# Gated recurrent attention between two mixture-of-experts feed-forward half-steps

A Trainium2 kernel in Tile, and a series of changes to it. Each change is traced through the code, then its result is given.

The kernel keeps all activations `x_t` in SBUF and runs a routed feed-forward stage, four chunks of gated recurrent attention, and a second routed feed-forward stage over four batches. Large matmuls use `mm3`, which multiplies F32R high and low parts made by `split`; Scalar does activations and high parts, Vector does scans, norms and most low parts, GpSimd does weight low parts and gating products. Transposed features `X` and switch weights share the four `big` slots, weights and hidden tiles share 14 `w` slots, working tiles share 29 `sp` slots, and PSUM is divided into 5 `mm` and 3 `aux` banks. Tile derives all semaphores from the reads and writes, and a tile whose tag is full waits at its first write until an earlier tile of that tag has had its last access.

## The inputs

The reference program's inputs, by name, type and shape:

~~~text
L0_attn_x: float32 [4, 512, 512]
L0_attn_w_in: float32 [2560, 512]
L0_attn_w_out: float32 [512, 512]
L0_ffn_switch_w: float32 [8, 262144]
L0_ffn_switch_b: float32 [8]
L0_ffn_w1: float32 [8, 32, 32]
L0_ffn_b1: float32 [8, 32]
L0_ffn_w2: float32 [8, 32, 32]
L0_ffn_b2: float32 [8, 32]
L0_ffn_w3: float32 [512, 512]
L0_ffn_b3: float32 [512]
~~~

## The kernel

This version passes the check below.

~~~python
from contextlib import ExitStack
import concourse.bass as bass
import concourse.tile as tile
from concourse import mybir
from concourse.masks import make_identity
from concourse._compat import with_exitstack
F32 = mybir.dt.float32
F32R = mybir.dt.float32r
I32 = mybir.dt.int32
AF = mybir.ActivationFunctionType
ALU = mybir.AluOpType
AX = mybir.AxisListType
P = 128
B, S, D = 4, 512, 512
H = 16
HD = D // H
DR = 16
E = 8
NST = S // P
NKC = D // P
CHUNK = 64
LN_EPS = 1e-5
RMS_EPS = 1.1920928955078125e-07
PMIN = 1e-6
RSQRT_SEED = float(0x5F3759DF)
NSET = 2
@with_exitstack
def kernel_body(
    ctx: ExitStack,
    tc: tile.TileContext,
    x: bass.AP,
    w_in: bass.AP,
    w_out: bass.AP,
    switch_w: bass.AP,
    switch_b: bass.AP,
    w1e: bass.AP,
    w2e: bass.AP,
    b12e: bass.AP,
    w3: bass.AP,
    b3: bass.AP,
    out: bass.AP,
):
    nc = tc.nc
    const = ctx.enter_context(tc.tile_pool(name="const", bufs=1))
    big = ctx.enter_context(tc.tile_pool(name="big", bufs=4))
    wts = ctx.enter_context(tc.tile_pool(name="wts", bufs=14))
    stg = ctx.enter_context(tc.tile_pool(name="stg", bufs=2))
    sp = ctx.enter_context(tc.tile_pool(name="sp", bufs=29))
    small = ctx.enter_context(tc.tile_pool(name="small", bufs=2))
    ps_mm = ctx.enter_context(tc.tile_pool(name="ps_mm", bufs=5, space=bass.MemoryType.PSUM))
    ps_aux = ctx.enter_context(tc.tile_pool(name="ps_aux", bufs=3, space=bass.MemoryType.PSUM))
    def mm_bank(name):
        return ps_mm.tile([P, 512], F32, tag="mm", name=name)
    def aux_bank(name):
        return ps_aux.tile([P, 512], F32, tag="aux", name=name)
    def slot(name, dtype=F32):
        return sp.tile([P, 512], dtype, tag="s", name=name)
    x_t = {}
    NPC = D // (2 * HD)
    def load_sw(stage, st):
        t = big.tile([P, NPC, E * 2 * HD], F32, tag="big", name=f"sw{stage}_{st}")
        for i in range(0, NPC, 2):
            nc.sync.dma_start(t[:, i : i + 2, :], switch_w[st, :, i : i + 2, :])
        return t.rearrange("p i (e d) -> p i e d", e=E)
    def load_x(st):
        for b in range(B):
            t = const.tile([P, D], F32, tag=f"x{st}_{b}", name=f"x{st}_{b}")
            nc.sync.dma_start(t, x[b, st * P : (st + 1) * P, :])
            x_t[b, st] = t
    sw1 = []
    for xs in ((0,), (1, 2), (3,), ()):
        for st in xs:
            load_x(st)
        sw1.append(load_sw(1, len(sw1)))
    swb = const.tile([P, E], F32, tag="swb", name="swb")
    nc.scalar.dma_start(swb, switch_b.partition_broadcast(P))
    hb3 = const.tile([P, D], F32, tag="hb3", name="hb3")
    nc.scalar.dma_start(hb3, b3.partition_broadcast(P))
    w1_t = const.tile([P, HD, E], F32, tag="w1_t", name="w1_t")
    w2_t = const.tile([P, HD, E], F32, tag="w2_t", name="w2_t")
    b12_t = const.tile([P, 2, E], F32, tag="b12_t", name="b12_t")
    for j in range(4):
        r = slice(j * HD, (j + 1) * HD)
        nc.scalar.dma_start(w1_t[r], w1e)
        nc.scalar.dma_start(w2_t[r], w2e)
        nc.scalar.dma_start(b12_t[r], b12e)
    ident = const.tile([P, P], F32, tag="ident", name="ident")
    make_identity(nc, ident)
    ones = const.tile([P, P], F32, tag="ones", name="ones")
    nc.gpsimd.memset(ones, 1.0)
    rms_eps = const.tile([P, 1], F32, tag="rms_eps", name="rms_eps")
    nc.gpsimd.memset(rms_eps, RMS_EPS)
    two = const.tile([P, 1], F32, tag="two", name="two")
    nc.gpsimd.memset(two, 2.0)
    lower = const.tile([P, E, E], F32, tag="lower", name="lower")
    nc.gpsimd.memset(lower, 1.0)
    nc.gpsimd.affine_select(
        out=lower,
        in_=lower,
        pattern=[[1, E], [-1, E]],
        compare_op=ALU.is_gt,
        fill=0.0,
        base=0,
        channel_multiplier=0,
    )
    diag = const.tile([P, DR], F32, tag="diag", name="diag")
    nc.vector.tensor_reduce(
        diag, ident.rearrange("p (j d i) -> p d j i", d=DR, i=2), AX.XY, ALU.add
    )
    head = const.tile([P, 4], F32, tag="head", name="head")
    nc.vector.tensor_reduce(head, ident.rearrange("p (j d) -> p j d", d=HD), AX.X, ALU.add)
    pair = const.tile([P, 2], F32, tag="pair", name="pair")
    nc.vector.tensor_add(pair, head[:, 0:2], head[:, 2:4])
    batch = {n: const.tile([P, n], F32, tag=f"batch{n}", name=f"batch{n}") for n in (2, 4)}
    rows = ident.rearrange("p (a d i) -> p a i d", a=2, i=2)
    for a in range(2):
        nc.vector.tensor_reduce(batch[4][:, 2 * a : 2 * a + 2], rows[:, a], AX.X, ALU.add)
    nc.vector.tensor_add(batch[2], batch[4][:, 0:2], batch[4][:, 2:4])
    hm = const.tile([P, 4, 8], F32, tag="hm", name="hm")
    nc.vector.tensor_scalar(
        hm, head.unsqueeze(2).to_broadcast([P, 4, 8]), 1.0 / HD, None, ALU.mult
    )
    spread = const.tile([P, B, 4, HD], F32R, tag="spread", name="spread")
    for b in range(B):
        nc.vector.tensor_copy(
            spread[:, b],
            ident[:, b * HD : (b + 1) * HD]
            .rearrange("p (j r) -> p j r", r=8)[:, :, 0:1]
            .to_broadcast([P, 4, HD]),
        )
    nc.gpsimd.tensor_scalar(hb3, hb3, 0.5, None, ALU.mult)
    bds = []
    for i in range(NSET):
        hi = const.tile([P, 2, P], F32R, tag=f"bdh{i}", name=f"bdh{i}")
        lo = const.tile([P, 2, P], F32R, tag=f"bdl{i}", name=f"bdl{i}")
        w2d = const.tile([P, 2, HD], F32, tag=f"bd2{i}", name=f"bd2{i}")
        for t in (hi, lo, w2d):
            nc.gpsimd.memset(t.bitcast(F32) if t.dtype == F32R else t, 0.0)
        bds.append((hi, lo, w2d))
    def split(src, hi, lo, lo_engine):
        nc.scalar.copy(hi, src)
        lo_engine.tensor_tensor(lo, src, hi, ALU.subtract)
    def load_split(src, name):
        f = stg.tile([P, 512], F32, tag="stg", name=f"{name}_f")
        nc.sync.dma_start(f, src)
        hi = wts.tile([P, 512], F32R, tag="w", name=f"{name}_h")
        lo = wts.tile([P, 512], F32R, tag="w", name=f"{name}_l")
        split(f, hi, lo, nc.gpsimd)
        return hi, lo
    def mm3(ps, a, b, first, last):
        (ah, al), (bh, bl) = a, b
        nc.tensor.matmul(ps, lhsT=ah, rhs=bh, start=first, stop=False)
        nc.tensor.matmul(ps, lhsT=ah, rhs=bl, start=False, stop=False)
        nc.tensor.matmul(ps, lhsT=al, rhs=bh, start=False, stop=last)
    class Norm:
        def __init__(self, srcs, name):
            self.srcs = srcs
            self.r, self.nb = layer_norm(srcs, name)
        def apply(self, i, out, cols=slice(None)):
            nc.scalar.activation(
                out,
                self.srcs[i][:, cols],
                AF.Identity,
                bias=self.nb[:, i : i + 1],
                scale=self.r[:, i : i + 1],
            )
    def layer_norm(srcs, name):
        mv = small.tile([P, 4, 2], F32, tag="mv", name=f"mv_{name}")
        for i, src in enumerate(srcs):
            stats = small.tile([P, nc.vector.BN_STATS_DIM], F32, tag="stats", name=f"st_{name}_{i}")
            nc.vector.bn_stats(stats, src)
            nc.vector.bn_aggr(mv[:, i, :], stats)
        v = small.tile([P, 4], F32, tag="ln_v", name=f"v_{name}")
        nc.vector.tensor_scalar(v, mv[:, :, 1], LN_EPS, None, ALU.add)
        r = small.tile([P, 4], F32, tag="ln_r", name=f"r_{name}")
        nc.vector.tensor_scalar(
            r.bitcast(I32), v.bitcast(I32), -0.5, RSQRT_SEED, ALU.mult, ALU.add
        )
        t = small.tile([P, 4], F32, tag="ln_t", name=f"t_{name}")
        for _ in range(3):
            nc.vector.tensor_mul(t, r, r)
            nc.vector.scalar_tensor_tensor(t, t, -0.5, v, ALU.mult, ALU.mult)
            nc.vector.scalar_tensor_tensor(r, t, 1.5, r, ALU.add, ALU.mult)
        nb = small.tile([P, 4], F32, tag="ln_n", name=f"n_{name}")
        nc.vector.scalar_tensor_tensor(nb, mv[:, :, 0], -1.0, r, ALU.mult, ALU.mult)
        return r, nb
    class Features:
        def __init__(self, xls, name, keep):
            self.xls, self.name, self.keep = xls, name, keep
            self.X = big.tile([P, 2, NKC, S], F32R, tag="big", name=f"X_{name}")
            self.kept = []
        def chunk(self, kc):
            tp = aux_bank(f"tp_{self.name}_{kc}")
            for st in range(NST):
                nc.tensor.transpose(
                    tp[:, st * P : (st + 1) * P], self.xls(st, kc), ident
                )
            split(tp, self.X[:, 0, kc, :], self.X[:, 1, kc, :], nc.vector)
            if self.keep:
                xf = slot(f"xf_{self.name}_{kc}")
                nc.scalar.copy(xf, tp)
                self.kept.append(xf)
        def part(self, kc):
            return self.X[:, 0, kc, :], self.X[:, 1, kc, :]
    class Router:
        def __init__(self, stage, bs):
            self.stage, self.bs = stage, bs
            self.acc = mm_bank(f"acc{stage}")
        def tokens(self, st, sw):
            pairs = self.bs[::2]
            ng = 4 // len(pairs)
            n = D // DR // ng
            for gg in range(n):
                for q in range(4):
                    g = gg * ng + q % ng
                    half, gh = divmod(g, D // DR // 2)
                    sub = D // DR // NPC
                    nc.tensor.matmul(
                        self.acc[q * HD : (q + 1) * HD, : E * DR],
                        lhsT=xp[pairs[q // ng], st, half][:, gh * HD : (gh + 1) * HD],
                        rhs=sw[:, g // sub, :, g % sub * DR : (g % sub + 1) * DR],
                        start=(st == 0 and gg == 0),
                        stop=(st == NST - 1 and gg == n - 1),
                    )
        def finish(self):
            return select(self.stage, self.bs, self.acc)
    def select(stage, bs, acc):
        nb = len(bs)
        block = batch[nb]
        picked = slot(f"picked{stage}")[:, : E * DR].rearrange("p (e d) -> p e d", d=DR)
        nc.vector.tensor_mul(
            picked,
            acc[:, : E * DR].rearrange("p (e d) -> p e d", d=DR),
            diag.unsqueeze(1).to_broadcast([P, E, DR]),
        )
        part = small.tile([P, E], F32, tag="part", name=f"part{stage}")
        nc.vector.tensor_reduce(part, picked, AX.X, ALU.add)
        partb = small.tile([P, nb, E], F32, tag="partb", name=f"partb{stage}")
        nc.vector.tensor_mul(
            partb,
            part.unsqueeze(1).to_broadcast([P, nb, E]),
            block.unsqueeze(2).to_broadcast([P, nb, E]),
        )
        lg = aux_bank(f"lg{stage}")
        nc.tensor.matmul(
            lg[:, : nb * E],
            lhsT=ones,
            rhs=partb.rearrange("p b e -> p (b e)"),
            start=True,
            stop=True,
        )
        probs = small.tile([P, nb, E], F32, tag="probs", name=f"probs{stage}")
        nc.vector.tensor_add(
            probs,
            lg[:, : nb * E].rearrange("p (b e) -> p b e", e=E),
            swb.unsqueeze(1).to_broadcast([P, nb, E]),
        )
        red = small.tile([P, nb], F32, tag="red", name=f"max{stage}")
        nc.vector.tensor_reduce(red, probs, AX.X, ALU.max)
        nc.vector.tensor_sub(probs, probs, red.unsqueeze(2).to_broadcast([P, nb, E]))
        nc.scalar.activation(probs, probs, AF.Exp)
        rsum = small.tile([P, nb], F32, tag="red", name=f"sum{stage}")
        nc.vector.tensor_reduce(rsum, probs, AX.X, ALU.add)
        nc.vector.reciprocal(rsum, rsum)
        nc.vector.tensor_mul(probs, probs, rsum.unsqueeze(2).to_broadcast([P, nb, E]))
        before = small.tile([P, nb, E, E], F32, tag="before", bufs=1, name=f"before{stage}")
        tied = small.tile([P, nb, E, E], F32, tag="tied", bufs=1, name=f"tied{stage}")
        rank = small.tile([P, nb, E], F32, tag="rank", name=f"rank{stage}")
        other = probs.unsqueeze(2).to_broadcast([P, nb, E, E])
        own = probs.unsqueeze(3).to_broadcast([P, nb, E, E])
        nc.vector.tensor_tensor(tied, other, own, ALU.is_equal)
        nc.vector.tensor_tensor(before, other, own, ALU.is_gt)
        nc.vector.tensor_mul(tied, tied, lower.unsqueeze(1).to_broadcast([P, nb, E, E]))
        nc.vector.tensor_add(before, before, tied)
        nc.vector.tensor_reduce(rank, before, AX.X, ALU.add)
        hot = small.tile([P, 2, nb, E], F32, tag="hot", name=f"hot{stage}")
        for k in range(2):
            nc.vector.tensor_scalar(hot[:, k], rank, float(k), None, ALU.is_equal)
        mix = small.tile([P, nb, 3, E], F32, tag="mix", name=f"mix{stage}")
        nc.vector.tensor_scalar(mix[:, :, 0], hot[:, 1], pair[:, 1:2], None, ALU.mult)
        nc.vector.scalar_tensor_tensor(
            mix[:, :, 0], hot[:, 0], pair[:, 0:1], mix[:, :, 0], ALU.mult, ALU.add
        )
        nc.vector.tensor_mul(mix[:, :, 1], mix[:, :, 0], probs)
        nc.vector.tensor_add(mix[:, :, 2], hot[:, 0], hot[:, 1])
        nc.vector.tensor_mul(mix[:, :, 2], mix[:, :, 2], probs)
        bprod = small.tile([P, nb, 2, E], F32, tag="bprod", name=f"bprod{stage}")
        nc.vector.tensor_mul(
            bprod, mix[:, :, 0::2, :], b12_t.unsqueeze(1).to_broadcast([P, nb, 2, E])
        )
        biases = small.tile([P, nb, 2], F32, tag="biases", name=f"biases{stage}")
        nc.vector.tensor_reduce(biases, bprod, AX.X, ALU.add)
        return {b: (hot[:, :, i], mix[:, i], biases[:, i]) for i, b in enumerate(bs)}
    nset = [0]
    def choose(stage, b, chosen):
        hot, mix, biases = chosen
        hi, lo, w2d = bds[nset[0] % NSET]
        nset[0] += 1
        prod = slot(f"prod{stage}_{b}").rearrange("p (k f e) -> p k f e", k=2, e=E)
        nc.vector.tensor_mul(
            prod,
            w1_t.unsqueeze(1).to_broadcast([P, 2, HD, E]),
            hot.unsqueeze(2).to_broadcast([P, 2, HD, E]),
        )
        sel = small.tile([P, 2 * HD], F32, tag="sel", name=f"sel{stage}_{b}")
        nc.vector.tensor_reduce(sel.rearrange("p (k f) -> p k f", k=2), prod, AX.X, ALU.add)
        prod2 = slot(f"prod2{stage}_{b}")[:, : HD * E].rearrange("p (f e) -> p f e", e=E)
        nc.vector.tensor_mul(
            prod2, w2_t, mix[:, 1].unsqueeze(1).to_broadcast([P, HD, E])
        )
        sel2 = small.tile([P, HD], F32, tag="sel2", name=f"sel2{stage}_{b}")
        nc.vector.tensor_reduce(sel2, prod2, AX.X, ALU.add)
        for j in range(4):
            r = slice(j * HD, (j + 1) * HD)
            cols = slice(j % 2 * 2 * HD, (j % 2 + 1) * 2 * HD)
            split(sel[r], hi[r, j // 2, cols], lo[r, j // 2, cols], nc.vector)
        for j in range(2):
            r = slice(j * 2 * HD, (j + 1) * 2 * HD)
            nc.gpsimd.tensor_copy(w2d[r, j, :], sel2[r])
        return hi, lo, w2d, biases
    def load_w3(stage):
        return [load_split(w3[kc], f"w3{stage}_{kc}") for kc in range(NKC)]
    class Ffn:
        def __init__(self, stage, b, xls, last):
            self.stage, self.b, self.last = stage, b, last
            self.feat = Features(xls, f"f{stage}_{b}", True)
            self.hs = {}
            self.oT = []
        def choose(self, chosen):
            self.hi, self.lo, self.w2d, self.biases = choose(self.stage, self.b, chosen)
        def hidden(self, hc):
            self.hs[hc] = []
            for u in range(2):
                n = f"{self.stage}_{self.b}_{hc}_{u}"
                ph = mm_bank(f"ph{n}")
                mm3(ph, (self.hi[:, u, :], self.lo[:, u, :]), self.feat.part(hc), True, True)
                h = wts.tile([P, 512], F32, tag="w", name=f"h{n}")
                nc.scalar.activation(h, ph, AF.Gelu, bias=self.biases[:, 0:1])
                self.hs[hc].append(h)
        def mixed(self, hc):
            n = f"{self.stage}_{self.b}_{hc}"
            po = mm_bank(f"po{n}")
            for u, h in enumerate(self.hs.pop(hc)):
                nc.tensor.matmul(
                    po[u * 2 * HD : (u + 1) * 2 * HD, :],
                    lhsT=self.w2d.rearrange("p h d -> p (h d)"),
                    rhs=h,
                    start=True,
                    stop=True,
                )
            o = self.feat.kept[hc]
            nc.vector.scalar_tensor_tensor(o, po, self.biases[:, 1:2], o, ALU.add, ALU.add)
            oh = slot(f"oh{n}", F32R)
            ol = slot(f"ol{n}", F32R)
            split(o, oh, ol, nc.vector)
            self.oT.append((oh, ol))
        def project(self, w3s, sts=range(NST)):
            b = self.b
            for st in sts:
                t = slice(st * P, (st + 1) * P)
                py = mm_bank(f"py{self.stage}_{b}_{st}")
                for kc in range(NKC):
                    oh, ol = self.oT[kc]
                    mm3(py, (oh[:, t], ol[:, t]), w3s[kc], kc == 0, kc == NKC - 1)
                xs = x_t[b, st]
                nc.vector.scalar_tensor_tensor(xs, py, 0.5, xs, ALU.mult, ALU.add)
                if self.last:
                    nc.sync.dma_start(out[b, t, :], xs)
    def add_b3(b, st):
        nc.gpsimd.tensor_add(x_t[b, st], x_t[b, st], hb3)
    start_t = const.tile([P, S], F32, tag="start", name="start_t")
    nc.gpsimd.memset(start_t, 0.0)
    def load_wi(c, which):
        return load_split(w_in[c, which], f"wi{c}_{which}")
    def proj(name, w, X):
        wh, wl = (t.rearrange("p (k m) -> p k m", k=NKC) for t in w)
        ps = mm_bank(name)
        for kc in range(NKC):
            mm3(
                ps,
                (wh[:, kc, :], wl[:, kc, :]),
                (X[:, 0, kc, :], X[:, 1, kc, :]),
                kc == 0,
                kc == NKC - 1,
            )
        return ps
    class Chunk:
        def __init__(self, c):
            self.c = c
            self.wq = load_wi(c, 0)
            self.qs, self.ys, self.ta, self.v, self.g = {}, {}, {}, {}, {}
        def q(self, b, X):
            c = self.c
            if b == 0:
                self.ms = aux_bank(f"ms{c}")
            pq = proj(f"pq_{c}_{b}", self.wq, X)
            q = slot(f"q_{c}_{b}")
            nc.scalar.copy(q, pq)
            sq = slot(f"sq_{c}_{b}")
            nc.scalar.activation(sq, pq, AF.Square)
            nc.tensor.matmul(
                self.ms[b * HD : (b + 1) * HD, :],
                lhsT=hm.rearrange("p j r -> p (j r)"),
                rhs=sq,
                start=True,
                stop=True,
            )
            self.qs[b] = q
        def norm(self):
            c = self.c
            rq = slot(f"rq_{c}")
            nc.scalar.activation(rq, self.ms, AF.Sqrt, bias=rms_eps)
            nc.vector.reciprocal(rq, rq)
            self.rh = slot(f"rh_{c}", F32R)
            self.rl = slot(f"rl_{c}", F32R)
            split(rq, self.rh, self.rl, nc.vector)
        def load(self):
            self.w = {i: load_wi(self.c, i) for i in (1, 3, 2, 4)}
            self.wo = load_split(w_out[self.c], f"wo{self.c}")
        def memory(self, b, X):
            self.keys(b, X)
            self.values(b, X)
            self.gates(b, X)
        def keys(self, b, X):
            n = f"{self.c}_{b}"
            pk = proj(f"pk_{n}", self.w[1], X)
            t = slot(f"t_{n}")
            nc.scalar.activation(t, pk, AF.Tanh)
            pa = proj(f"pa_{n}", self.w[3], X)
            a = slot(f"a_{n}")
            nc.scalar.activation(a, pa, AF.Sigmoid, bias=two)
            self.ta[b] = (t, a)
        def values(self, b, X):
            n = f"{self.c}_{b}"
            pv = proj(f"pv_{n}", self.w[2], X)
            v = slot(f"v_{n}")
            nc.scalar.copy(v, pv)
            self.v[b] = v
        def gates(self, b, X):
            n = f"{self.c}_{b}"
            v = self.v[b]
            rb = aux_bank(f"rb_{n}")
            lhsT = spread[:, b].rearrange("p j d -> p (j d)")
            nc.tensor.matmul(rb, lhsT=lhsT, rhs=self.rh, start=True, stop=False)
            nc.tensor.matmul(rb, lhsT=lhsT, rhs=self.rl, start=False, stop=True)
            q = self.qs[b]
            nc.vector.tensor_mul(q, rb, q)
            pg = proj(f"pg_{n}", self.w[4], X)
            gate = slot(f"g_{n}")
            nc.scalar.activation(gate, pg, AF.Sigmoid)
            nc.gpsimd.tensor_mul(q, q, gate)
            nc.scalar.activation(gate, pg, AF.Sigmoid, scale=-1.0)
            nc.gpsimd.tensor_mul(gate, gate, v)
            self.g[b] = gate
        def scan(self, b):
            n = f"{self.c}_{b}"
            t, a = self.ta.pop(b)
            v, q, gate = self.v.pop(b), self.qs.pop(b), self.g.pop(b)
            nc.vector.tensor_scalar(a, a, 0.9995, 0.6, ALU.min, ALU.max)
            nc.vector.tensor_copy(
                start_t.rearrange("p (n c) -> p n c", c=CHUNK)[:, :, 0:1],
                a.rearrange("p (n c) -> p n c", c=CHUNK)[:, :, 0:1],
            )
            prefix = slot(f"prefix_{n}")
            nc.vector.tensor_tensor_scan(prefix, a, start_t, 0.0, ALU.mult, ALU.max)
            nc.vector.scalar_tensor_tensor(t, t, 1.0 / PMIN, v, ALU.mult, ALU.mult)
            nc.vector.scalar_tensor_tensor(t, prefix, PMIN, t, ALU.min, ALU.mult)
            nc.vector.tensor_tensor_scan(t, a, t, 0.0, ALU.mult, ALU.add)
            nc.vector.tensor_mul(t, t, q)
            nc.vector.tensor_add(t, t, gate)
            yh = slot(f"yh_{n}", F32R)
            yl = slot(f"yl_{n}", F32R)
            split(t, yh, yl, nc.vector)
            self.ys[b] = (yh, yl)
        def output(self, b):
            yh, yl = self.ys.pop(b)
            for st in range(NST):
                r = slice(st * P, (st + 1) * P)
                pz = aux_bank(f"pz_{self.c}_{b}_{st}")
                mm3(pz, (yh[:, r], yl[:, r]), self.wo, True, True)
                xs = x_t[b, st]
                nc.vector.tensor_add(xs, pz, xs)
    xp = {}
    fs = {}
    def new_xp(stage, bp, st):
        for half in range(2):
            xp[bp, st, half] = slot(f"xp{stage}_{bp}_{st}_{half}")
    def apply_xp(norm, i, b, st):
        for half in range(2):
            cols = slice(half * (D // 2), (half + 1) * (D // 2))
            norm.apply(i, xp[b // 2 * 2, st, half][:, b % 2 :: 2], cols)
        add_b3(b, st)
    def new_ffn(stage, b):
        tiles = {(st, half): xp[b // 2 * 2, st, half] for st in range(NST) for half in range(2)}
        def cols(st, kc):
            return tiles[st, kc // 2][:, kc % 2 * 2 * P + b % 2 : (kc % 2 + 1) * 2 * P : 2]
        fs[stage, b] = Ffn(stage, b, cols, stage == 2)
    def norm_attention(b):
        norm = Norm([x_t[b, st] for st in range(NST)], f"a_{b}")
        xls = []
        for st in range(NST):
            xl = slot(f"xl_{b}_{st}")
            norm.apply(st, xl)
            xls.append(xl)
        return lambda st, kc: xls[st][:, kc * P : (kc + 1) * P]
    def norm_ffn2(b):
        norm = Norm([x_t[b, st] for st in range(NST)], f"r2_{b}")
        for st in range(NST):
            if b % 2 == 0:
                new_xp(2, b, st)
            apply_xp(norm, st, b, st)
    def features(stage, b):
        new_ffn(stage, b)
        for kc in range(NKC):
            fs[stage, b].feat.chunk(kc)
    r1 = Router("1", list(range(B)))
    for st in range(NST):
        norm = Norm([x_t[b, st] for b in range(B)], f"r1_{st}")
        for b in range(B):
            if b % 2 == 0:
                new_xp(1, b, st)
            apply_xp(norm, b, b, st)
    for st in range(NST):
        r1.tokens(st, sw1[st])
        if st and st < 3:
            features(1, st - 1)
    chosen = r1.finish()
    fs[1, 0].choose(chosen[0])
    features(1, 2)
    w3s = load_w3(1)
    c0 = Chunk(0)
    As = {}
    def ffn_units(stage, before, after):
        n = B * NKC
        for u in range(n + 2):
            b, hc = divmod(u, NKC)
            before(u)
            if u < n:
                fs[stage, b].hidden(hc)
            if u == 0:
                new_ffn(stage, 3)
            if u < NKC:
                fs[stage, 3].feat.chunk(hc)
            if 1 <= u <= n:
                fs[stage, (u - 1) // NKC].mixed((u - 1) % NKC)
            if hc == 1 and b + 1 < B:
                fs[stage, b + 1].choose(chosen[b + 1])
            if hc == 1 and b >= 1:
                fs[stage, b - 1].project(w3s)
            after(u)
    def before(u):
        b, hc = divmod(u - 8, NKC)
        if b >= 0:
            if hc == 0:
                As[b] = Features(axl[b], f"a_{b}", False)
            As[b].chunk(hc)
    axl = {}
    def after(u):
        b, hc = divmod(u - 5, NKC)
        if b >= 0 and hc == 0:
            axl[b] = norm_attention(b)
    ffn_units(1, before, after)
    c0.q(0, As[0].X)
    As[2].chunk(2)
    As[2].chunk(3)
    c0.q(1, As[1].X)
    c0.q(2, As[2].X)
    As[3] = Features(axl[3], "a_3", False)
    for kc in range(NKC):
        As[3].chunk(kc)
    c0.q(3, As[3].X)
    ch = c0
    for c in range(NKC - 1):
        ch.norm()
        ch.load()
        for b in range(B):
            ch.memory(b, As[b].X)
            if b:
                ch.output(b - 1)
            ch.scan(b)
        nxt = Chunk(c + 1)
        for b in range(B):
            nxt.q(b, As[b].X)
            if b == 1:
                ch.output(3)
        ch = nxt
    ch.norm()
    ch.load()
    r20 = Router("20", [0, 1])
    ch.memory(0, As[0].X)
    ch.scan(0)
    sw = [load_sw("20", 0)]
    ch.memory(1, As[1].X)
    sw.append(load_sw("20", 1))
    ch.output(0)
    norm_ffn2(0)
    ch.scan(1)
    ch.memory(2, As[2].X)
    sw.append(load_sw("20", 2))
    ch.output(1)
    norm_ffn2(1)
    ch.scan(2)
    w3s = load_w3(2)
    ch.keys(3, As[3].X)
    ch.values(3, As[3].X)
    for st in range(NST):
        if st == 3:
            sw.append(load_sw("20", 3))
        r20.tokens(st, sw[st])
    chosen = r20.finish()
    ch.gates(3, As[3].X)
    features(2, 0)
    features(2, 1)
    fs[2, 0].choose(chosen[0])
    ch.scan(3)
    ch.output(2)
    sw = [load_sw("22", st) for st in range(NST)]
    norm_ffn2(2)
    def hidden(u):
        fs[2, u // NKC].hidden(u % NKC)
    def mixed(u):
        fs[2, u // NKC].mixed(u % NKC)
    hidden(0)
    for u in range(1, 3):
        hidden(u)
        mixed(u - 1)
    fs[2, 1].choose(chosen[1])
    hidden(3)
    mixed(2)
    ch.output(3)
    norm_ffn2(3)
    for u in range(4, 6):
        hidden(u)
        mixed(u - 1)
    fs[2, 0].project(w3s)
    r22 = Router("22", [2, 3])
    for st in range(NST):
        r22.tokens(st, sw[st])
    chosen = r22.finish()
    for u in range(6, 8):
        hidden(u)
        mixed(u - 1)
    features(2, 2)
    mixed(7)
    fs[2, 2].choose(chosen[2])
    fs[2, 1].project(w3s)
    features(2, 3)
    fs[2, 3].choose(chosen[3])
    hidden(8)
    for u in range(9, B * NKC):
        hidden(u)
        mixed(u - 1)
        if u == 13:
            fs[2, 2].project(w3s)
    mixed(B * NKC - 1)
    fs[2, 3].project(w3s)
def kernel(
    L0_attn_x,
    L0_attn_w_in,
    L0_attn_w_out,
    L0_ffn_switch_w,
    L0_ffn_switch_b,
    L0_ffn_w1,
    L0_ffn_b1,
    L0_ffn_w2,
    L0_ffn_b2,
    L0_ffn_w3,
    L0_ffn_b3,
):
    import numpy as np
    import concourse.bacc as bacc
    from concourse.bass_utils import run_bass_kernel_spmd
    w_in = (
        np.asarray(L0_attn_w_in)
        .reshape(5, NKC, P, NKC, P)
        .transpose(1, 0, 4, 3, 2)
        .reshape(NKC, 5, P, D)
    )
    w_out = np.asarray(L0_attn_w_out).T.reshape(NKC, P, D)
    switch_w = (
        np.asarray(L0_ffn_switch_w)
        .reshape(E, NST, P, D // (2 * HD), 2 * HD)
        .transpose(1, 2, 3, 0, 4)
        .reshape(NST, P, D // (2 * HD), E * 2 * HD)
    )
    w1 = np.asarray(L0_ffn_w1).transpose(2, 1, 0)
    w2 = np.asarray(L0_ffn_w2).transpose(2, 1, 0)
    b12 = np.stack([np.asarray(L0_ffn_b1).T, np.asarray(L0_ffn_b2).T], axis=1)
    w3 = np.asarray(L0_ffn_w3).T.reshape(NKC, P, D)
    nc = bacc.Bacc("TRN2", target_bir_lowering=False, num_devices=1)
    arrays, args = {}, []
    for name, a in (
        ("x", L0_attn_x),
        ("w_in", w_in),
        ("w_out", w_out),
        ("switch_w", switch_w),
        ("switch_b", L0_ffn_switch_b),
        ("w1", w1),
        ("w2", w2),
        ("b12", b12),
        ("w3", w3),
        ("b3", L0_ffn_b3),
    ):
        a = np.ascontiguousarray(a)
        arrays[f"in_{name}"] = a
        args.append(
            nc.dram_tensor(f"in_{name}", a.shape, mybir.dt.from_np(a.dtype), kind="ExternalInput").ap()
        )
    args.append(nc.dram_tensor("out_0", (B, S, D), F32, kind="ExternalOutput").ap())
    with tile.TileContext(nc) as tc:
        kernel_body(tc, *args)
    r = run_bass_kernel_spmd(nc, [arrays], core_ids=[0])
    return r.results[0]["out_0"]
~~~

## The check

Each version is built for the chip and then run in the instruction-level simulator with its race detector on. The run must end, and the outputs must be finite and agree with the reference within bounds. A version can fail by a data race (a PSUM bank conflict among them), a semaphore race, a deadlock, NaN or inf, wrong values, a read of memory that it has not written, or a refusal by the build. The simulator fills memory that was never written with NaN and refuses most reads of bytes that still belong to an earlier tile. Tile gives a tile its slot at its first write; tiles of one tag take their slots in the order in which the code first writes them, while other ready work may be reordered; a deadlock over slots is found when the kernel is built.

## Change 1, to the kernel above

~~~diff
--- before.py
+++ after.py
@@ -610,49 +610,50 @@
     chosen = r20.finish()
     ch.gates(3, As[3].X)
     features(2, 0)
+    fs[2, 0].choose(chosen[0])
+    ch.output(2)
+    sw = [load_sw("22", st) for st in range(2)]
+    ch.scan(3)
+    norm_ffn2(2)
+    r22 = Router("22", [2, 3])
+    def unit(u):
+        if u < B * NKC:
+            fs[2, u // NKC].hidden(u % NKC)
+        if u:
+            fs[2, (u - 1) // NKC].mixed((u - 1) % NKC)
+    unit(0)
     features(2, 1)
-    fs[2, 0].choose(chosen[0])
-    ch.scan(3)
-    ch.output(2)
-    sw = [load_sw("22", st) for st in range(NST)]
-    norm_ffn2(2)
-    def hidden(u):
-        fs[2, u // NKC].hidden(u % NKC)
-    def mixed(u):
-        fs[2, u // NKC].mixed(u % NKC)
-    hidden(0)
-    for u in range(1, 3):
-        hidden(u)
-        mixed(u - 1)
-    fs[2, 1].choose(chosen[1])
-    hidden(3)
-    mixed(2)
+    unit(1)
     ch.output(3)
     norm_ffn2(3)
-    for u in range(4, 6):
-        hidden(u)
-        mixed(u - 1)
-    fs[2, 0].project(w3s)
-    r22 = Router("22", [2, 3])
-    for st in range(NST):
+    unit(2)
+    fs[2, 1].choose(chosen[1])
+    unit(3)
+    for st in range(2):
         r22.tokens(st, sw[st])
+        sw.append(load_sw("22", st + 2))
+    unit(4)
+    unit(5)
+    fs[2, 0].project(w3s, range(0, 1))
+    r22.tokens(2, sw[2])
+    fs[2, 0].project(w3s, range(1, 3))
+    r22.tokens(3, sw[3])
     chosen = r22.finish()
-    for u in range(6, 8):
-        hidden(u)
-        mixed(u - 1)
+    fs[2, 0].project(w3s, range(3, 4))
+    unit(6)
     features(2, 2)
-    mixed(7)
+    unit(7)
     fs[2, 2].choose(chosen[2])
+    unit(8)
+    unit(9)
     fs[2, 1].project(w3s)
     features(2, 3)
+    unit(10)
     fs[2, 3].choose(chosen[3])
-    hidden(8)
-    for u in range(9, B * NKC):
-        hidden(u)
-        mixed(u - 1)
+    for u in range(11, B * NKC + 1):
+        unit(u)
         if u == 13:
             fs[2, 2].project(w3s)
-    mixed(B * NKC - 1)
     fs[2, 3].project(w3s)
 def kernel(
     L0_attn_x,
@@ -707,7 +708,7 @@
             nc.dram_tensor(f"in_{name}", a.shape, mybir.dt.from_np(a.dtype), kind="ExternalInput").ap()
         )
     args.append(nc.dram_tensor("out_0", (B, S, D), F32, kind="ExternalOutput").ap())
-    with tile.TileContext(nc) as tc:
+    with tile.TileContext(nc, schedule_with_timeline_sim=True) as tc:
         kernel_body(tc, *args)
     r = run_bass_kernel_spmd(nc, [arrays], core_ids=[0])
     return r.results[0]["out_0"]
~~~

The change reorders the second feed-forward stage into `unit` calls, loads two of the "22" switch weights first and one more after each of the first two `r22.tokens` calls, splits `fs[2, 0].project`, and builds with `schedule_with_timeline_sim=True`. Two things are to be checked: whether the four `big` slots come free in first-write order for `sw22_2`, `sw22_3` and each `X`, and whether the 29 `sp` slots hold both `xp` pairs when `norm_ffn2(2)` precedes `features(2, 1)`.

When `features(2, 0)` starts, the tiles in `big` are `sw20_1`, `sw20_2`, `sw20_3` and the `X` of `As[3]`. Their last readers, `r20.tokens` and `ch.gates(3, As[3].X)`, are earlier lines. `X_f2_0`, `sw22_0`, `sw22_1` and `X_f2_1` take those four slots. `unit(3)` ends the reads of `X_f2_0` and the two `r22.tokens` calls end those of `sw22_0` and `sw22_1`, so `sw22_2` and `sw22_3` are served. `X_f2_2` follows `r22.tokens(3, sw[3])`, and `X_f2_3` follows `unit(7)`, the last reader of `X_f2_1`. Every wait in `big` points backward.

At `norm_ffn2(2)` the live `sp` tiles are 8 of `xp` pair 0, 4 kept by `features(2, 0)`, and batch 3's `yh` and `yl`: 14. Pair 2 adds 8 and `features(2, 1)` adds 4, so at most 26 of 29 are held, and pair 0 ends there.

In `w`, chunk 3 holds 10 of 14 slots, so `w32_2_h` waits for `ch.keys(3, As[3].X)`. That later line reads no `w32` tile and may be scheduled first, so no circle forms.

Verdict: it passes the check.

Result: the version passed the check.

## Change 2, on top of change 1

~~~diff
--- before.py
+++ after.py
@@ -708,7 +708,7 @@
             nc.dram_tensor(f"in_{name}", a.shape, mybir.dt.from_np(a.dtype), kind="ExternalInput").ap()
         )
     args.append(nc.dram_tensor("out_0", (B, S, D), F32, kind="ExternalOutput").ap())
-    with tile.TileContext(nc, schedule_with_timeline_sim=True) as tc:
+    with tile.TileContext(nc, linearize=True) as tc:
         kernel_body(tc, *args)
     r = run_bass_kernel_spmd(nc, [arrays], core_ids=[0])
     return r.results[0]["out_0"]
~~~

The change replaces `schedule_with_timeline_sim=True` with `linearize=True` in the `TileContext` call and leaves the kernel body as it is. Two things are to be checked: whether each first write of tag "w" in `load_w3(2)` finds a slot whose last reader comes earlier in the code, and whether the same holds in `big` for the `load_sw` tiles and each `X`.

Chunk 3's `ch.load()` fills `h` and `l` tiles for `wi3_1`, `wi3_3`, `wi3_2`, `wi3_4` and `wo3`, which is 10 of the 14 `w` slots. In `w3s = load_w3(2)`, `w32_0` and `w32_1` take the other 4. The fifth tile, `w32_2_h`, is first written by `nc.scalar.copy(hi, src)` and needs a release. `wi3_1` and `wi3_3` are last read in `ch.keys(3, As[3].X)`, `wi3_2` in `ch.values(3, As[3].X)`, `wi3_4` in `ch.gates(3, As[3].X)`, `wo3` in `ch.output(3)`, and `w32_0` and `w32_1` in `project`. All of these lines come after `load_w3(2)`.

`linearize=True` holds instructions to code order. The copy waits for a slot that `ch.keys(3, As[3].X)` is the first to release, and that call stays behind the copy. The circle closes with 14 of 14 slots held.

In `big`, `sw20_0` to `sw20_2` follow the three `ch.memory` calls, `sw20_3` follows `r20.tokens(st, sw[st])` at `st` 0, and `sw22_2` follows `unit(3)`. That tag's waits point backward, so `w` alone stops the build.

Verdict: it deadlocks.

Result: the version deadlocked.

~~~text
DeadlockException: Deadlock detected!
Tile w32_2_h_3789 (needed by I-3791, InstTensorCopy from kernel.py::141) is waiting for a slot of tag 'w' of pool 'wts' (bufs=14); all of that tag's slots are held by w32_0_h_3777, w32_0_l_3778, w32_1_h_3783, w32_1_l_3784, wi3_1_h_3361, wi3_1_l_3362, wi3_2_h_3373, wi3_2_l_3374, wi3_3_h_3367, wi3_3_l_3368, wi3_4_h_3379, wi3_4_l_3380, wo3_h_3385, wo3_l_3386.
If the tiles on a line above must be live at the same time, raise bufs= for their tag or give some of them another tag.
  line 711, in kernel: with tile.TileContext(nc, linearize=True) as tc:
~~~

## Change 3, on top of change 1

~~~diff
--- before.py
+++ after.py
@@ -449,8 +449,7 @@
             gate = slot(f"g_{n}")
             nc.scalar.activation(gate, pg, AF.Sigmoid)
             nc.gpsimd.tensor_mul(q, q, gate)
-            nc.scalar.activation(gate, pg, AF.Sigmoid, scale=-1.0)
-            nc.gpsimd.tensor_mul(gate, gate, v)
+            nc.gpsimd.scalar_tensor_tensor(gate, gate, 1.0, v, ALU.subtract, ALU.mult)
             self.g[b] = gate
         def scan(self, b):
             n = f"{self.c}_{b}"
@@ -467,7 +466,7 @@
             nc.vector.scalar_tensor_tensor(t, prefix, PMIN, t, ALU.min, ALU.mult)
             nc.vector.tensor_tensor_scan(t, a, t, 0.0, ALU.mult, ALU.add)
             nc.vector.tensor_mul(t, t, q)
-            nc.vector.tensor_add(t, t, gate)
+            nc.vector.tensor_sub(t, t, gate)
             yh = slot(f"yh_{n}", F32R)
             yl = slot(f"yl_{n}", F32R)
             split(t, yh, yl, nc.vector)
@@ -708,7 +707,7 @@
             nc.dram_tensor(f"in_{name}", a.shape, mybir.dt.from_np(a.dtype), kind="ExternalInput").ap()
         )
     args.append(nc.dram_tensor("out_0", (B, S, D), F32, kind="ExternalOutput").ap())
-    with tile.TileContext(nc, schedule_with_timeline_sim=True) as tc:
+    with tile.TileContext(nc) as tc:
         kernel_body(tc, *args)
     r = run_bass_kernel_spmd(nc, [arrays], core_ids=[0])
     return r.results[0]["out_0"]
~~~

The change computes the `gate` term with one `nc.gpsimd.scalar_tensor_tensor` in place of a second sigmoid and a multiply, subtracts it in `scan`, and builds with the default scheduler. Two things are to be checked: whether the build accepts that instruction and it leaves in `gate` the value `tensor_sub` needs, and whether the tail's slot order completes without `schedule_with_timeline_sim`.

After the first sigmoid, `gate` holds g. The new line computes (g − 1) · v, and `nc.vector.tensor_sub(t, t, gate)` turns that into t + (1 − g) · v. Since sigmoid(−x) is 1 − sigmoid(x), this equals the removed pair followed by an addition, and `nc.gpsimd.tensor_mul(q, q, gate)` still reads g beforehand. The arithmetic is right.

The engine is not. A `scalar_tensor_tensor` runs only on the Vector engine. Each of the kernel's other calls of it is `nc.vector.scalar_tensor_tensor`; GpSimd is given `tensor_tensor`, `tensor_mul`, `tensor_add`, `tensor_scalar`, copies, memsets and `affine_select`. The line in `gates` names `nc.gpsimd`, and it is first traced from `ch.memory(b, As[b].X)` in the chunk loop, with `c` and `b` both 0.

For the tail, the diff adds no tile and moves no first write. Scheduling happens when the `TileContext` exits, whereas the instruction is created while `kernel_body` is still being traced. No slot order is computed, and the build refuses the program at that `gates` line.

Verdict: the build refuses it.

Result: the version was refused by the build.

~~~text
ValueError: I-1906: Engine Pool is invalid for TensorScalarPtr instruction. Must be DVE. A scalar_tensor_tensor runs only on the Vector engine (DVE), and the compiler refuses the program. Use nc.vector.scalar_tensor_tensor
  line 711, in kernel: kernel_body(tc, *args)
  line 576, in kernel_body: ch.memory(b, As[b].X)
  line 423, in memory: self.gates(b, X)
  line 452, in gates: nc.gpsimd.scalar_tensor_tensor(gate, gate, 1.0, v, ALU.subtract, ALU.mult)
~~~

## Change 4, to the kernel above

~~~diff
--- before.py
+++ after.py
@@ -139,7 +139,7 @@
         bds.append((hi, lo, w2d))
     def split(src, hi, lo, lo_engine):
         nc.scalar.copy(hi, src)
-        lo_engine.tensor_tensor(lo, src, hi, ALU.subtract)
+        return lo_engine.tensor_tensor(lo, src, hi, ALU.subtract)
     def load_split(src, name):
         f = stg.tile([P, 512], F32, tag="stg", name=f"{name}_f")
         nc.sync.dma_start(f, src)
@@ -155,14 +155,16 @@
     class Norm:
         def __init__(self, srcs, name):
             self.srcs = srcs
-            self.r, self.nb = layer_norm(srcs, name)
+            self.r, self.nb, self.last = layer_norm(srcs, name)
         def apply(self, i, out, cols=slice(None)):
-            nc.scalar.activation(
-                out,
-                self.srcs[i][:, cols],
-                AF.Identity,
-                bias=self.nb[:, i : i + 1],
-                scale=self.r[:, i : i + 1],
+            tc.keep_in_program_order(
+                nc.scalar.activation(
+                    out,
+                    self.srcs[i][:, cols],
+                    AF.Identity,
+                    bias=self.nb[:, i : i + 1],
+                    scale=self.r[:, i : i + 1],
+                )
             )
     def layer_norm(srcs, name):
         mv = small.tile([P, 4, 2], F32, tag="mv", name=f"mv_{name}")
@@ -182,8 +184,8 @@
             nc.vector.scalar_tensor_tensor(t, t, -0.5, v, ALU.mult, ALU.mult)
             nc.vector.scalar_tensor_tensor(r, t, 1.5, r, ALU.add, ALU.mult)
         nb = small.tile([P, 4], F32, tag="ln_n", name=f"n_{name}")
-        nc.vector.scalar_tensor_tensor(nb, mv[:, :, 0], -1.0, r, ALU.mult, ALU.mult)
-        return r, nb
+        last = nc.vector.scalar_tensor_tensor(nb, mv[:, :, 0], -1.0, r, ALU.mult, ALU.mult)
+        return r, nb, last.ins
     class Features:
         def __init__(self, xls, name, keep):
             self.xls, self.name, self.keep = xls, name, keep
@@ -224,6 +226,9 @@
                     )
         def finish(self):
             return select(self.stage, self.bs, self.acc)
+    def load_table(func, src):
+        t = small.tile([P, 1], F32, tag="table", name=f"table_{func.name}")
+        tc.keep_in_program_order(nc.scalar.activation(t, src, func))
     def select(stage, bs, acc):
         nb = len(bs)
         block = batch[nb]
@@ -259,6 +264,8 @@
         nc.vector.tensor_reduce(red, probs, AX.X, ALU.max)
         nc.vector.tensor_sub(probs, probs, red.unsqueeze(2).to_broadcast([P, nb, E]))
         nc.scalar.activation(probs, probs, AF.Exp)
+        if stage == "1":
+            load_table(AF.Gelu, probs[:, 0, 0:1])
         rsum = small.tile([P, nb], F32, tag="red", name=f"sum{stage}")
         nc.vector.tensor_reduce(rsum, probs, AX.X, ALU.add)
         nc.vector.reciprocal(rsum, rsum)
@@ -313,11 +320,11 @@
         for j in range(4):
             r = slice(j * HD, (j + 1) * HD)
             cols = slice(j % 2 * 2 * HD, (j % 2 + 1) * 2 * HD)
-            split(sel[r], hi[r, j // 2, cols], lo[r, j // 2, cols], nc.vector)
+            last = split(sel[r], hi[r, j // 2, cols], lo[r, j // 2, cols], nc.vector)
         for j in range(2):
             r = slice(j * 2 * HD, (j + 1) * 2 * HD)
             nc.gpsimd.tensor_copy(w2d[r, j, :], sel2[r])
-        return hi, lo, w2d, biases
+        return hi, lo, w2d, biases, last.ins
     def load_w3(stage):
         return [load_split(w3[kc], f"w3{stage}_{kc}") for kc in range(NKC)]
     class Ffn:
@@ -327,7 +334,8 @@
             self.hs = {}
             self.oT = []
         def choose(self, chosen):
-            self.hi, self.lo, self.w2d, self.biases = choose(self.stage, self.b, chosen)
+            self.hi, self.lo, self.w2d, self.biases, last = choose(self.stage, self.b, chosen)
+            return last
         def hidden(self, hc):
             self.hs[hc] = []
             for u in range(2):
@@ -352,7 +360,7 @@
             nc.vector.scalar_tensor_tensor(o, po, self.biases[:, 1:2], o, ALU.add, ALU.add)
             oh = slot(f"oh{n}", F32R)
             ol = slot(f"ol{n}", F32R)
-            split(o, oh, ol, nc.vector)
+            split(o, oh, ol, nc.gpsimd)
             self.oT.append((oh, ol))
         def project(self, w3s, sts=range(NST)):
             b = self.b
@@ -509,6 +517,7 @@
             if b % 2 == 0:
                 new_xp(2, b, st)
             apply_xp(norm, st, b, st)
+        return norm.last
     def features(stage, b):
         new_ffn(stage, b)
         for kc in range(NKC):
@@ -520,13 +529,14 @@
             if b % 2 == 0:
                 new_xp(1, b, st)
             apply_xp(norm, b, b, st)
+    load_table(AF.Exp, two)
     for st in range(NST):
         r1.tokens(st, sw1[st])
         if st and st < 3:
             features(1, st - 1)
     chosen = r1.finish()
-    fs[1, 0].choose(chosen[0])
-    features(1, 2)
+    with tc.issue_after(fs[1, 0].choose(chosen[0])):
+        features(1, 2)
     w3s = load_w3(1)
     c0 = Chunk(0)
     As = {}
@@ -557,13 +567,14 @@
     axl = {}
     def after(u):
         b, hc = divmod(u - 5, NKC)
-        if b >= 0 and hc == 0:
+        if 0 <= b < 3 and hc == 0:
             axl[b] = norm_attention(b)
     ffn_units(1, before, after)
-    c0.q(0, As[0].X)
     As[2].chunk(2)
     As[2].chunk(3)
+    c0.q(0, As[0].X)
     c0.q(1, As[1].X)
+    axl[3] = norm_attention(3)
     c0.q(2, As[2].X)
     As[3] = Features(axl[3], "a_3", False)
     for kc in range(NKC):
@@ -598,8 +609,8 @@
     ch.memory(2, As[2].X)
     sw.append(load_sw("20", 2))
     ch.output(1)
-    norm_ffn2(1)
-    ch.scan(2)
+    with tc.issue_after(norm_ffn2(1)):
+        ch.scan(2)
     w3s = load_w3(2)
     ch.keys(3, As[3].X)
     ch.values(3, As[3].X)
@@ -610,28 +621,30 @@
     chosen = r20.finish()
     ch.gates(3, As[3].X)
     features(2, 0)
-    features(2, 1)
     fs[2, 0].choose(chosen[0])
+    ch.output(2)
     ch.scan(3)
-    ch.output(2)
     sw = [load_sw("22", st) for st in range(NST)]
-    norm_ffn2(2)
     def hidden(u):
         fs[2, u // NKC].hidden(u % NKC)
     def mixed(u):
         fs[2, u // NKC].mixed(u % NKC)
+    new_ffn(2, 1)
     hidden(0)
     for u in range(1, 3):
+        for kc in range(2 * u - 2, 2 * u):
+            fs[2, 1].feat.chunk(kc)
         hidden(u)
         mixed(u - 1)
-    fs[2, 1].choose(chosen[1])
+    ch.output(3)
     hidden(3)
     mixed(2)
-    ch.output(3)
-    norm_ffn2(3)
+    fs[2, 1].choose(chosen[1])
+    norm_ffn2(2)
     for u in range(4, 6):
         hidden(u)
         mixed(u - 1)
+    norm_ffn2(3)
     fs[2, 0].project(w3s)
     r22 = Router("22", [2, 3])
     for st in range(NST):
~~~

The change adds ordering constraints and `load_table` calls, moves one `split` to `nc.gpsimd`, and reorders attention and feed-forward steps. Two things are to be checked: whether `fs[2, 1].feat.X`, first written after four "22" `load_sw` tiles, gets a `big` slot from work that does not wait on it, and whether the orders set by `keep_in_program_order` and `issue_after` agree with every dependency and slot release.

In `big` the first writes run `X_f2_0`, `sw22_0` to `sw22_3`, then `X_f2_1`. Three switch tiles take the slots beside `X_f2_0`, and `sw22_3` takes its slot once `hidden(3)` has read it. All four slots now hold switch weights, and `X_f2_1` waits for `r22.tokens(0, sw[0])` to release `sw22_0`.

Those tokens read the pair 2 `xp` tiles, whose batch 3 columns come from `norm_ffn2(3)`, which needs `x_t` after `ch.output(3)`. The `pz` banks of `ch.output(3)` have tag `aux`, and the code writes them after `tp_f2_1_3`. That tile needs one of 3 `aux` banks, held by `tp_f2_1_0`, `tp_f2_1_1` and `tp_f2_1_2`. Their reader `split(tp, ...)` writes `X_f2_1`, which has no slot. The circle is closed.

Each `issue_after` block puts Vector work behind an instruction traced earlier: `features(1, 2)` behind a `choose`, `ch.scan(2)` behind `norm_ffn2(1)`. `keep_in_program_order`, by its name, asks for printed order. None of these reverses a dependency, and the circle needs none of them. The build deadlocks.

Verdict: it deadlocks.

Result: the version deadlocked.

~~~text
DeadlockException: Deadlock detected!
Tile tp_f2_1_3_4210 (needed by I-4211, InstMatmult from kernel.py::197) is waiting for a slot of tag 'aux' of pool 'ps_aux' (bufs=3); all of that tag's slots are held by tp_f2_1_0_4163, tp_f2_1_1_4172, tp_f2_1_2_4201.
Tile X_f2_1_4150 (needed by I-4168, InstTensorCopy from kernel.py::141) is waiting for a slot of tag 'big' of pool 'big' (bufs=4); all of that tag's slots are held by sw22_0_4130, sw22_1_4135, sw22_2_4140, sw22_3_4145.
If the tiles on a line above must be live at the same time, raise bufs= for their tag or give some of them another tag.
  line 723, in kernel: with tile.TileContext(nc) as tc:
~~~

## Change 5, on top of change 1

~~~diff
--- before.py
+++ after.py
@@ -467,7 +467,7 @@
             nc.vector.scalar_tensor_tensor(t, prefix, PMIN, t, ALU.min, ALU.mult)
             nc.vector.tensor_tensor_scan(t, a, t, 0.0, ALU.mult, ALU.add)
             nc.vector.tensor_mul(t, t, q)
-            nc.vector.tensor_add(t, t, gate)
+            nc.vector.tensor_sub(t, t, gate)
             yh = slot(f"yh_{n}", F32R)
             yl = slot(f"yl_{n}", F32R)
             split(t, yh, yl, nc.vector)
@@ -708,7 +708,7 @@
             nc.dram_tensor(f"in_{name}", a.shape, mybir.dt.from_np(a.dtype), kind="ExternalInput").ap()
         )
     args.append(nc.dram_tensor("out_0", (B, S, D), F32, kind="ExternalOutput").ap())
-    with tile.TileContext(nc, schedule_with_timeline_sim=True) as tc:
+    with tile.TileContext(nc) as tc:
         kernel_body(tc, *args)
     r = run_bass_kernel_spmd(nc, [arrays], core_ids=[0])
     return r.results[0]["out_0"]
~~~

The change replaces `tensor_add(t, t, gate)` in `scan` with `tensor_sub(t, t, gate)` and builds with the default scheduler instead of `schedule_with_timeline_sim=True`. Two things are to be checked: whether the value `gates` leaves in `gate` has the sign that the subtraction requires, and whether every slot wait in the tail is met under the default scheduler's order.

In `gates`, the first `AF.Sigmoid` gives g, and `nc.gpsimd.tensor_mul(q, q, gate)` folds it into `q`. The second activation, with `scale=-1.0`, overwrites `gate` with sigmoid(−pg), which is 1 − g and lies between 0 and 1. `nc.gpsimd.tensor_mul(gate, gate, v)` then leaves +(1 − g) · v. No line negates it. After `nc.vector.tensor_mul(t, t, q)`, `t` holds the gated memory, and `tensor_sub` takes the bypass term away where the blend adds it. Each element of `t` is off by 2(1 − g) · v, in 4 chunks times 4 batches, or 16 calls of `scan`.

The diff creates no tile and moves no reader. In `w`, the 10 chunk 3 tiles and four `w32` tiles fill 14 slots, and `w32_2_h` waits for `ch.keys(3, As[3].X)`, which needs no `w32` tile and can be scheduled first. In `big`, `sw22_2` and `sw22_3` follow `unit(3)` and `r22.tokens`, the readers that free their slots. The slot waits are met.

The program runs to its end, and `yh` and `yl` carry the error through `output` into `x_t` and `out`.

Verdict: it gives wrong values.

Result: the version gave wrong values.

~~~text
output 0 (4, 512, 512): relative error 2.031e-01 (under 2e-2 is asked for); farthest at (2, 58, 263): -0.4505378007888794 for 1.0333038568496704
~~~
